# A change to a kernel

A Trainium2 kernel in Tile. Each change is traced through the code before it is run; then its result is given, and at the end why.

## The reference

~~~python
import numpy as np
import jax
import jax.numpy as jnp
def _softmax(x, axis=-1):
    return jax.nn.softmax(x, axis=axis)
def _gelu(x):
    return jax.nn.gelu(x, approximate=True)
def _silu(x):
    return jax.nn.silu(x)
def _sigmoid(x):
    return jax.nn.sigmoid(x)
def _layernorm(x, axis=-1, eps=1e-5):
    m = jnp.mean(x, axis=axis, keepdims=True)
    v = jnp.var(x, axis=axis, keepdims=True)
    return (x - m) / jnp.sqrt(v + eps)
def _scatter_add(tgt, idx, src, axis=0):
    return tgt.at[idx].add(src)
def _segment_sum(src, seg, n):
    return jax.ops.segment_sum(src, seg, n)
kernel_name = 'mk_conv_preact_d2_conv_nchw256_d268d0'
def setup_inputs(seed: int = 0):
    np.random.seed(seed)
    _w = jnp.asarray
    def _rec_inputs():
        import jax
        import jax.numpy as jnp
        _gk = jax.random.key(seed)
        x = 7.22e-05 + 1 * jax.random.normal(jax.random.fold_in(_gk, 1), (32, 256, 32, 32), jnp.float32)
        return x
    x = _rec_inputs()
    def _L0_conv_setup():
        import jax, jax.numpy as jnp
        import numpy as np
        EXP_BITS = 5
        MAN_BITS = 10
        STRIDE = 1
        PAD = 1
        def float_quantize(x, exp_bits=EXP_BITS, man=MAN_BITS):
            emax = 2 ** (exp_bits - 1) - 1
            emin = 1 - emax
            ax = jnp.abs(x)
            e = jnp.floor(jnp.log2(jnp.where(ax > 0, ax, 1.0)))
            e = jnp.clip(e, emin, emax)
            scale = jnp.exp2(e - man)
            q = jnp.round(x / scale) * scale
            maxval = (2.0 - 2.0 ** (-man)) * 2.0 ** emax
            q = jnp.clip(q, -maxval, maxval)
            return jnp.where(ax > 0, q, jnp.zeros_like(x))
        def quant_gemm(a, b):
            return float_quantize(float_quantize(a) @ float_quantize(b))
        def _unfold(x, kh, kw):
            p = jax.lax.conv_general_dilated_patches(x, (kh, kw), (STRIDE, STRIDE), [(PAD, PAD), (PAD, PAD)])
            B, CK, Ho, Wo = p.shape
            a = p.reshape(B, CK, Ho * Wo).transpose(0, 2, 1)
            return (a, Ho, Wo)
        key = jax.random.key(seed)
        k1, k2, k3 = jax.random.split(key, 3)
        B, C, H, W = (32, 256, 32, 32)
        O, K = (256, 3)
        fan_in = C * K * K
        bound = 1.0 / np.sqrt(fan_in)
        x = jax.random.normal(k1, (B, C, H, W), dtype=jnp.float32)
        weight = jax.random.uniform(k2, (O, C, K, K), dtype=jnp.float32, minval=-bound, maxval=bound)
        bias = jax.random.uniform(k3, (O,), dtype=jnp.float32, minval=-bound, maxval=bound)
        return {'x': x, 'weight': weight, 'bias': bias}
    _L0_conv_all = _L0_conv_setup()
    _L0_conv_in = {k: v for k, v in _L0_conv_all.items() if k in ('weight', 'bias', )}
    del _L0_conv_all
    def _L1_conv_setup():
        import jax, jax.numpy as jnp
        import numpy as np
        K = 7
        PAD = 3
        G = 16
        GC = 16
        BN_EPS = 1e-05
        key = jax.random.key(seed)
        ks = jax.random.split(key, 6)
        C = 256
        Cr = C // 4
        O2 = K * K * G
        x = jax.random.normal(ks[0], (4, C, 56, 56), dtype=jnp.float32)
        w1 = jax.random.normal(ks[1], (Cr, C), dtype=jnp.float32) * (1.0 / np.sqrt(C))
        bn_gamma = jnp.ones((Cr,), dtype=jnp.float32)
        bn_beta = jnp.zeros((Cr,), dtype=jnp.float32)
        bn_mean = jax.random.normal(ks[2], (Cr,), dtype=jnp.float32) * 0.1
        bn_var = jax.random.uniform(ks[3], (Cr,), dtype=jnp.float32, minval=0.5, maxval=1.5)
        w2 = jax.random.normal(ks[4], (O2, Cr), dtype=jnp.float32) * (1.0 / np.sqrt(Cr))
        b2 = jnp.zeros((O2,), dtype=jnp.float32)
        return {'x': x, 'w1': w1, 'bn_gamma': bn_gamma, 'bn_beta': bn_beta, 'bn_mean': bn_mean, 'bn_var': bn_var, 'w2': w2, 'b2': b2}
    _L1_conv_all = _L1_conv_setup()
    _L1_conv_in = {k: v for k, v in _L1_conv_all.items() if k in ('w1', 'bn_gamma', 'bn_beta', 'bn_mean', 'bn_var', 'w2', 'b2', )}
    del _L1_conv_all
    return {
        "x": x,
        "L0_conv_weight": _L0_conv_in["weight"],
        "L0_conv_bias": _L0_conv_in["bias"],
        "L1_conv_w1": _L1_conv_in["w1"],
        "L1_conv_bn_gamma": _L1_conv_in["bn_gamma"],
        "L1_conv_bn_beta": _L1_conv_in["bn_beta"],
        "L1_conv_bn_mean": _L1_conv_in["bn_mean"],
        "L1_conv_bn_var": _L1_conv_in["bn_var"],
        "L1_conv_w2": _L1_conv_in["w2"],
        "L1_conv_b2": _L1_conv_in["b2"],
    }
def reference(x, L0_conv_weight, L0_conv_bias, L1_conv_w1, L1_conv_bn_gamma, L1_conv_bn_beta, L1_conv_bn_mean, L1_conv_bn_var, L1_conv_w2, L1_conv_b2):
    import jax
    import jax.numpy as jnp
    def _L0_conv_ref(x, weight, bias):
        import jax, jax.numpy as jnp
        import numpy as np
        EXP_BITS = 5
        MAN_BITS = 10
        STRIDE = 1
        PAD = 1
        def float_quantize(x, exp_bits=EXP_BITS, man=MAN_BITS):
            emax = 2 ** (exp_bits - 1) - 1
            emin = 1 - emax
            ax = jnp.abs(x)
            e = jnp.floor(jnp.log2(jnp.where(ax > 0, ax, 1.0)))
            e = jnp.clip(e, emin, emax)
            scale = jnp.exp2(e - man)
            q = jnp.round(x / scale) * scale
            maxval = (2.0 - 2.0 ** (-man)) * 2.0 ** emax
            q = jnp.clip(q, -maxval, maxval)
            return jnp.where(ax > 0, q, jnp.zeros_like(x))
        def quant_gemm(a, b):
            return float_quantize(float_quantize(a) @ float_quantize(b))
        def _unfold(x, kh, kw):
            p = jax.lax.conv_general_dilated_patches(x, (kh, kw), (STRIDE, STRIDE), [(PAD, PAD), (PAD, PAD)])
            B, CK, Ho, Wo = p.shape
            a = p.reshape(B, CK, Ho * Wo).transpose(0, 2, 1)
            return (a, Ho, Wo)
        B = x.shape[0]
        O, C, kh, kw = weight.shape
        a, Ho, Wo = _unfold(x, kh, kw)
        a2 = a.reshape(B * Ho * Wo, C * kh * kw)
        w2 = weight.reshape(O, -1)
        out = quant_gemm(a2, w2.T) + bias[None, :]
        out = out.reshape(B, Ho * Wo, O).transpose(0, 2, 1)
        return out.reshape(B, O, Ho, Wo)
    def _L1_conv_ref(x, w1, bn_gamma, bn_beta, bn_mean, bn_var, w2, b2):
        import jax, jax.numpy as jnp
        import numpy as np
        K = 7
        PAD = 3
        G = 16
        GC = 16
        BN_EPS = 1e-05
        b, C, H, W = x.shape
        y = jnp.einsum('oc,bchw->bohw', w1, x)
        scale = bn_gamma * jax.lax.rsqrt(bn_var + BN_EPS)
        y = jax.nn.relu(y * scale[None, :, None, None] + (bn_beta - bn_mean * scale)[None, :, None, None])
        w = jnp.einsum('oc,bchw->bohw', w2, y) + b2[None, :, None, None]
        w = w.reshape(b, G, K * K, H, W)
        xp = jnp.pad(x, ((0, 0), (0, 0), (PAD, PAD), (PAD, PAD)))
        patches = jnp.stack([xp[:, :, i:i + H, j:j + W] for i in range(K) for j in range(K)], axis=2)
        patches = patches.reshape(b, G, GC, K * K, H, W)
        out = jnp.einsum('bgkhw,bgckhw->bgchw', w, patches)
        return out.reshape(b, C, H, W)
    def _gn(v, G=32, eps=1e-5):
        B_, C_, H_, W_ = v.shape
        g = v.reshape(B_, G, C_ // G, H_, W_)
        m = jnp.mean(g, axis=(2, 3, 4), keepdims=True)
        s = jnp.var(g, axis=(2, 3, 4), keepdims=True)
        return ((g - m) / jnp.sqrt(s + eps)).reshape(v.shape)
    def _ln_c(v, eps=1e-6):
        m = jnp.mean(v, axis=1, keepdims=True)
        s = jnp.var(v, axis=1, keepdims=True)
        return (v - m) / jnp.sqrt(s + eps)
    def _ln_t(v, eps=1e-5):
        m = jnp.mean(v, axis=-1, keepdims=True)
        s = jnp.var(v, axis=-1, keepdims=True)
        return (v - m) / jnp.sqrt(s + eps)
    def _to_tokens(v):
        B_, C_, H_, W_ = v.shape
        return v.reshape(B_, C_, H_ * W_).transpose(0, 2, 1)
    def _from_tokens(t, like):
        B_, C_, H_, W_ = like.shape
        return t.transpose(0, 2, 1).reshape(B_, C_, H_, W_)
    x = x + _L0_conv_ref(_gn(x), L0_conv_weight, L0_conv_bias)
    x = x + _L1_conv_ref(_gn(x), L1_conv_w1, L1_conv_bn_gamma, L1_conv_bn_beta, L1_conv_bn_mean, L1_conv_bn_var, L1_conv_w2, L1_conv_b2)
    return x
~~~

## The kernel

This version passes the check below.

~~~python
from contextlib import ExitStack
import concourse.bass as bass
import concourse.tile as tile
from concourse import mybir
from concourse.masks import make_identity
from concourse._compat import with_exitstack
F16 = mybir.dt.float16
F32 = mybir.dt.float32
AF = mybir.ActivationFunctionType
ALU = mybir.AluOpType
P = 128
B, C, H, W = 32, 256, 32, 32
N = H * W
NT = 512
RT = NT // W
CH = C // P
K0, PAD0 = 3, 1
H0 = H + 2 * PAD0
K1, PAD1 = 7, 3
H1 = H + 2 * PAD1
TAPS = K1 * K1
CR = 64
G = 16
PE_EVERY = 4
GC = C // G
GN = 8
GN_EPS = 1e-5
BN_EPS = 1e-5
F16_MAX = 65504.0
@with_exitstack
def tile_quant_conv_then_involution(
    ctx: ExitStack,
    tc: tile.TileContext,
    x: bass.AP,
    w0: bass.AP,
    bias0: bass.AP,
    w1: bass.AP,
    bn_gamma: bass.AP,
    bn_beta: bass.AP,
    bn_mean: bass.AP,
    bn_var: bass.AP,
    w2: bass.AP,
    b2: bass.AP,
    out: bass.AP,
):
    nc = tc.nc
    PSUM = bass.MemoryType.PSUM
    const = ctx.enter_context(tc.tile_pool(name="const", bufs=1))
    xpool = ctx.enter_context(tc.tile_pool(name="xpool", bufs=3))
    x1pool = ctx.enter_context(tc.tile_pool(name="x1pool", bufs=2))
    small = ctx.enter_context(tc.tile_pool(name="small", bufs=2))
    prodp = ctx.enter_context(tc.tile_pool(name="prodp", bufs=6))
    work = ctx.enter_context(tc.tile_pool(name="work", bufs=2))
    ps_w = ctx.enter_context(tc.tile_pool(name="ps_w", bufs=2, space=PSUM))
    ps_acc = ctx.enter_context(tc.tile_pool(name="ps_acc", bufs=1, space=PSUM))
    ps_m = ctx.enter_context(tc.tile_pool(name="ps_m", bufs=2, space=PSUM))
    def load_x(b):
        xt = xpool.tile([P, CH, N], F32, tag="x", name=f"x_{b}")
        nc.sync.dma_start(xt, x[b].rearrange("(h p) n -> p h n", p=P))
        return xt
    def rsqrt(v, shape, tag):
        s = small.tile(shape, F32, tag=f"{tag}_s", name=f"{tag}_s")
        nc.scalar.activation(s, v, AF.Sqrt)
        r = small.tile(shape, F32, tag=f"{tag}_r", name=f"{tag}_r")
        nc.vector.reciprocal(r, s)
        t = small.tile(shape, F32, tag=f"{tag}_t", name=f"{tag}_t")
        nc.vector.tensor_mul(t, r, r)
        nc.vector.tensor_mul(t, t, v)
        nc.vector.tensor_scalar(t, t, -0.5, 1.5, ALU.mult, ALU.add)
        o = small.tile(shape, F32, tag=f"{tag}_o", name=f"{tag}_o")
        nc.vector.tensor_mul(o, r, t)
        return o
    x_tiles = {b: load_x(b) for b in range(2)}
    avg = const.tile([P, P], F32, name="avg")
    nc.gpsimd.memset(avg, 1.0 / GN)
    avg_g = avg.rearrange("p (g r) -> p g r", r=GN)
    for base, mult, step in ((0, 1, -GN), (GN - 1, -1, GN)):
        nc.gpsimd.affine_select(
            out=avg_g,
            in_=avg_g,
            compare_op=ALU.is_ge,
            fill=0.0,
            base=base,
            pattern=[[step, P // GN], [0, GN]],
            channel_multiplier=mult,
        )
    ident = const.tile([P, P], F32, name="ident")
    make_identity(nc, ident)
    xq_pad = [const.tile([P, CH, H0, H0], F16, name=f"xq_{i}") for i in range(2)]
    xn_pad = [const.tile([P, CH, H1, H1], F32, name=f"xn_{i}") for i in range(2)]
    for t in (*xq_pad, *xn_pad):
        nc.gpsimd.memset(t, 0.0)
    wq = const.tile([P, CH, K0 * K0, C], F16, name="wq")
    w2x = const.tile([P, TAPS, G, GC], F32, name="w2x")
    with tc.tile_pool(name="stage", bufs=2) as stage:
        for kh in range(CH):
            wf = stage.tile([P, K0 * K0, C], F32, tag="wf", name=f"wf_{kh}")
            nc.scalar.dma_start(wf, w0[kh * P : (kh + 1) * P])
            nc.vector.tensor_scalar(wq[:, kh], wf, F16_MAX, -F16_MAX, ALU.min, ALU.max)
        w2s = stage.tile([P, TAPS, G], F32, tag="w2s", name="w2s", bufs=1)
        for r in range(2):
            nc.scalar.dma_start(w2s[r * CR : (r + 1) * CR], w2)
        nc.gpsimd.tensor_copy(
            w2x.rearrange("p k g c -> p (k g) c"),
            w2s.rearrange("p k g -> p (k g)").unsqueeze(2).to_broadcast([P, TAPS * G, GC]),
        )
    bias_sb = const.tile([P, CH], F32, name="bias_sb")
    nc.sync.dma_start(bias_sb, bias0.rearrange("(h p) -> p h", p=P))
    w1_sb = const.tile([P, CH, CR], F32, name="w1_sb")
    nc.sync.dma_start(w1_sb, w1.rearrange("(h p) o -> p h o", p=P))
    b2_sb = const.tile([P, CH, TAPS], F32, name="b2_sb")
    for g in range(G):
        h, r = divmod(g * GC, P)
        nc.sync.dma_start(b2_sb[r : r + GC, h, :], b2[g].partition_broadcast(GC))
    bn = const.tile([P, 4], F32, name="bn")
    for i, v in enumerate((bn_gamma, bn_beta, bn_mean, bn_var)):
        for r in range(2):
            nc.scalar.dma_start(bn[r * CR : (r + 1) * CR, i : i + 1], v.unsqueeze(1))
    bn_ve = const.tile([P, 1], F32, name="bn_ve")
    nc.vector.tensor_scalar(bn_ve, bn[:, 3:4], BN_EPS, None, ALU.add)
    bn_r = rsqrt(bn_ve, [P, 1], "bn")
    bn_scale = const.tile([P, 1], F32, name="bn_scale")
    nc.vector.tensor_mul(bn_scale, bn[:, 0:1], bn_r)
    bn_shift = const.tile([P, 1], F32, name="bn_shift")
    nc.vector.tensor_mul(bn_shift, bn[:, 2:3], bn_scale)
    nc.vector.tensor_sub(bn_shift, bn[:, 1:2], bn_shift)
    def group_norm(src, dst, pad):
        st = small.tile([P, CH, N // NT, 6], F32, tag="st", name="st")
        mv = small.tile([P, CH, 2], F32, tag="mv", name="mv")
        for h in range(CH):
            for s in range(N // NT):
                nc.vector.bn_stats(st[:, h, s, :], src[:, h, s * NT : (s + 1) * NT])
            nc.vector.bn_aggr(mv[:, h, :], st[:, h].rearrange("p s k -> p (s k)"))
            yield
        pm = ps_m.tile([P, NT], F32, tag="m", name="pm")
        nc.tensor.matmul(pm[:, :CH], avg, mv[:, :, 0], start=True, stop=True)
        mean = small.tile([P, CH], F32, tag="mean", name="mean")
        nc.vector.tensor_copy(mean, pm[:, :CH])
        yield
        d = small.tile([P, CH], F32, tag="d", name="d")
        nc.vector.tensor_sub(d, mv[:, :, 0], mean)
        nc.vector.tensor_mul(d, d, d)
        nc.vector.tensor_add(d, d, mv[:, :, 1])
        pv = ps_m.tile([P, NT], F32, tag="m", name="pv")
        nc.tensor.matmul(pv[:, :CH], avg, d, start=True, stop=True)
        yield
        ve = small.tile([P, CH], F32, tag="ve", name="ve")
        nc.vector.tensor_scalar(ve, pv[:, :CH], GN_EPS, None, ALU.add)
        rstd = rsqrt(ve, [P, CH], "gn")
        yield
        for h in range(CH):
            nc.vector.tensor_scalar(
                dst[:, h, pad : pad + H, pad : pad + W],
                src[:, h].rearrange("p (r c) -> p r c", c=W),
                mean[:, h : h + 1],
                rstd[:, h : h + 1],
                ALU.subtract,
                ALU.mult,
            )
        yield
    def front(b, state):
        xt = x_tiles.pop(b)
        xq, xn = xq_pad[b % 2], xn_pad[b % 2]
        yield from group_norm(xt, xq, PAD0)
        x1 = x1pool.tile([P, CH, N], F32, tag="x1", name=f"x1_{b}")
        for nt in range(N // NT):
            for mh in range(CH):
                pc = ps_m.tile([P, NT], F32, tag="m", name="pc")
                n = 0
                for kh in range(CH):
                    for i in range(K0):
                        for j in range(K0):
                            nc.tensor.matmul(
                                pc,
                                wq[:, kh, i * K0 + j, mh * P : (mh + 1) * P],
                                xq[:, kh, nt * RT + i : nt * RT + i + RT, j : j + W],
                                start=n == 0,
                                stop=n == CH * K0 * K0 - 1,
                            )
                            n += 1
                        yield
                q = work.tile([P, NT], F16, tag="q", name="q")
                nc.vector.tensor_scalar(q, pc, F16_MAX, -F16_MAX, ALU.min, ALU.max)
                cols = slice(nt * NT, (nt + 1) * NT)
                nc.vector.scalar_tensor_tensor(
                    x1[:, mh, cols], q, bias_sb[:, mh : mh + 1], xt[:, mh, cols], ALU.add, ALU.add
                )
                yield
        yield from group_norm(x1, xn, PAD1)
        py = ps_m.tile([P, NT], F32, tag="m", name="py")
        for nt in range(N // NT):
            r0 = PAD1 + nt * RT
            for kh in range(CH):
                nc.tensor.matmul(
                    py[nt * CR : (nt + 1) * CR, :],
                    w1_sb[:, kh, :],
                    xn[:, kh, r0 : r0 + RT, PAD1 : PAD1 + W],
                    start=kh == 0,
                    stop=kh == CH - 1,
                )
        y = work.tile([P, NT], F32, tag="y", name=f"y_{b}")
        nc.scalar.activation(y, py, AF.Relu, bias=bn_shift, scale=bn_scale)
        state[b] = (x1, xn, y)
        yield
    def involution(b, x1, xn, y, step):
        assert (TAPS - 1) % PE_EVERY == 0 and PE_EVERY > 1
        ot = work.tile([P, CH, N], F32, tag="ot", name=f"ot_{b}")
        for h in range(CH):
            acc = ps_acc.tile([P, N], F32, tag="acc", name="acc")
            accg = work.tile([P, N], F32, tag="accg", name="accg")
            for k in range(TAPS):
                i, j = divmod(k, K1)
                pw = ps_w.tile([P, N], F32, tag="pw", name="pw")
                for nt in range(N // NT):
                    rows = slice(nt * CR, (nt + 1) * CR)
                    nc.tensor.matmul(
                        pw[:, nt * NT : (nt + 1) * NT],
                        w2x[rows, k, h * P // GC : (h + 1) * P // GC, :].rearrange("p g c -> p (g c)"),
                        y[rows, :],
                        start=True,
                        stop=True,
                    )
                prod = accg if k == 1 else prodp.tile([P, N], F32, tag="prod", name="prod")
                nc.vector.scalar_tensor_tensor(
                    prod.rearrange("p (r c) -> p r c", c=W),
                    pw.rearrange("p (r c) -> p r c", c=W),
                    b2_sb[:, h, k : k + 1],
                    xn[:, h, i : i + H, j : j + W],
                    ALU.add,
                    ALU.mult,
                )
                if k % PE_EVERY == 0:
                    for nt in range(N // NT):
                        cols = slice(nt * NT, (nt + 1) * NT)
                        nc.tensor.matmul(acc[:, cols], ident, prod[:, cols], start=k == 0, stop=k == TAPS - 1)
                elif k > 1:
                    nc.gpsimd.tensor_tensor(accg, accg, prod, ALU.add)
                step()
            nc.vector.tensor_tensor(ot[:, h], acc, accg, ALU.add)
            nc.gpsimd.tensor_tensor(ot[:, h], ot[:, h], x1[:, h], ALU.add)
        nc.scalar.dma_start(out[b].rearrange("(h p) n -> p h n", p=P), ot)
    state = {}
    for _ in front(0, state):
        pass
    for b in range(B):
        if b + 2 < B:
            x_tiles[b + 2] = load_x(b + 2)
        ahead = front(b + 1, state) if b + 1 < B else iter(())
        involution(b, *state.pop(b), lambda: next(ahead, None))
        for _ in ahead:
            pass
_OUT = (B, C, H, W)
def kernel(**inputs):
    import numpy as np
    import concourse.bacc as bacc
    from concourse.bass_utils import run_bass_kernel_spmd
    v = {name: np.asarray(a) for name, a in inputs.items()}
    laid_out = {
        "x": v["x"].reshape(B, C, N),
        "w0": v["L0_conv_weight"].transpose(1, 2, 3, 0).reshape(C, K0 * K0, C),
        "bias0": v["L0_conv_bias"],
        "w1": v["L1_conv_w1"].T,
        "bn_gamma": v["L1_conv_bn_gamma"],
        "bn_beta": v["L1_conv_bn_beta"],
        "bn_mean": v["L1_conv_bn_mean"],
        "bn_var": v["L1_conv_bn_var"],
        "w2": v["L1_conv_w2"].reshape(G, TAPS, CR).transpose(2, 1, 0),
        "b2": v["L1_conv_b2"].reshape(G, TAPS),
    }
    nc = bacc.Bacc("TRN2", target_bir_lowering=False, num_devices=1)
    arrays, args = {}, []
    for name, a in laid_out.items():
        a = np.ascontiguousarray(a)
        arrays[f"in_{name}"] = a
        args.append(nc.dram_tensor(f"in_{name}", a.shape, mybir.dt.from_np(a.dtype), kind="ExternalInput").ap())
    args.append(nc.dram_tensor("out_0", (B, C, N), F32, kind="ExternalOutput").ap())
    with tile.TileContext(nc) as tc:
        tile_quant_conv_then_involution(tc, *args)
    r = run_bass_kernel_spmd(nc, [arrays], core_ids=[0])
    return r.results[0]["out_0"].reshape(_OUT)
~~~

## The check

Each version is built for the chip and then run in the instruction-level simulator with its race detector on. The run must end, and the outputs must be finite and agree with the reference within bounds. A version can fail by a data race, a semaphore race, a deadlock, NaN or inf, wrong values, a read of memory that it has not written, or a refusal by the build. The simulator fills memory that was never written with NaN and refuses most reads of bytes that still belong to an earlier tile. Tile gives a tile its slot at its first write; tiles of one tag take their slots in the order in which the code first writes them, while other ready work may be reordered; a deadlock over slots is found when the kernel is built.

## Change 1, to the kernel above

~~~diff
--- before.py
+++ after.py
@@ -17,16 +17,22 @@
 K0, PAD0 = 3, 1
 H0 = H + 2 * PAD0
 K1, PAD1 = 7, 3
-H1 = H + 2 * PAD1
 TAPS = K1 * K1
 CR = 64
 G = 16
-PE_EVERY = 4
 GC = C // G
 GN = 8
 GN_EPS = 1e-5
 BN_EPS = 1e-5
 F16_MAX = 65504.0
+Q = 4
+COLS = (tuple(range(0, 4)), tuple(range(4, 7)))
+DI = ((0, 4), (4, 7))
+BR = 8
+NB = H // BR
+T = 4
+HALF = H // 2
+XR = HALF + 2 * PAD1
 @with_exitstack
 def tile_quant_conv_then_involution(
     ctx: ExitStack,
@@ -40,19 +46,17 @@
     bn_mean: bass.AP,
     bn_var: bass.AP,
     w2: bass.AP,
-    b2: bass.AP,
     out: bass.AP,
 ):
     nc = tc.nc
     PSUM = bass.MemoryType.PSUM
     const = ctx.enter_context(tc.tile_pool(name="const", bufs=1))
     xpool = ctx.enter_context(tc.tile_pool(name="xpool", bufs=3))
-    x1pool = ctx.enter_context(tc.tile_pool(name="x1pool", bufs=2))
     small = ctx.enter_context(tc.tile_pool(name="small", bufs=2))
-    prodp = ctx.enter_context(tc.tile_pool(name="prodp", bufs=6))
     work = ctx.enter_context(tc.tile_pool(name="work", bufs=2))
+    dram = ctx.enter_context(tc.tile_pool(name="dram", bufs=2, space=bass.MemoryType.DRAM))
     ps_w = ctx.enter_context(tc.tile_pool(name="ps_w", bufs=2, space=PSUM))
-    ps_acc = ctx.enter_context(tc.tile_pool(name="ps_acc", bufs=1, space=PSUM))
+    ps_acc = ctx.enter_context(tc.tile_pool(name="ps_acc", bufs=2, space=PSUM))
     ps_m = ctx.enter_context(tc.tile_pool(name="ps_m", bufs=2, space=PSUM))
     def load_x(b):
         xt = xpool.tile([P, CH, N], F32, tag="x", name=f"x_{b}")
@@ -86,83 +90,96 @@
         )
     ident = const.tile([P, P], F32, name="ident")
     make_identity(nc, ident)
-    xq_pad = [const.tile([P, CH, H0, H0], F16, name=f"xq_{i}") for i in range(2)]
-    xn_pad = [const.tile([P, CH, H1, H1], F32, name=f"xn_{i}") for i in range(2)]
-    for t in (*xq_pad, *xn_pad):
-        nc.gpsimd.memset(t, 0.0)
+    shift = []
+    for v, cols in enumerate(COLS):
+        s = const.tile([P, W], F32, name=f"shift_{v}")
+        nc.gpsimd.memset(s, 0.0)
+        for q, dj in enumerate(cols):
+            rows = s[q * W : (q + 1) * W]
+            nc.gpsimd.affine_select(
+                out=rows,
+                in_=rows,
+                compare_op=ALU.not_equal,
+                fill=1.0,
+                base=PAD1 - dj,
+                pattern=[[-1, W]],
+                channel_multiplier=1,
+            )
+        shift.append(s)
+    xq = const.tile([P, CH, H0, H0], F16, name="xq")
+    nc.gpsimd.memset(xq, 0.0)
+    xpix = [const.tile([P, XR, C], F32, name=f"xpix_{i}") for i in range(2)]
+    nc.gpsimd.memset(xpix[0][:, :PAD1], 0.0)
+    nc.gpsimd.memset(xpix[1][:, XR - PAD1 :], 0.0)
+    y_pad = [const.tile([CR + 1, H, W + 2 * PAD1], F32, name=f"y_{i}") for i in range(2)]
+    for t in y_pad:
+        nc.gpsimd.memset(t[:CR], 0.0)
+        nc.gpsimd.memset(t[CR:], 1.0)
     wq = const.tile([P, CH, K0 * K0, C], F16, name="wq")
-    w2x = const.tile([P, TAPS, G, GC], F32, name="w2x")
     with tc.tile_pool(name="stage", bufs=2) as stage:
         for kh in range(CH):
             wf = stage.tile([P, K0 * K0, C], F32, tag="wf", name=f"wf_{kh}")
             nc.scalar.dma_start(wf, w0[kh * P : (kh + 1) * P])
             nc.vector.tensor_scalar(wq[:, kh], wf, F16_MAX, -F16_MAX, ALU.min, ALU.max)
-        w2s = stage.tile([P, TAPS, G], F32, tag="w2s", name="w2s", bufs=1)
-        for r in range(2):
-            nc.scalar.dma_start(w2s[r * CR : (r + 1) * CR], w2)
-        nc.gpsimd.tensor_copy(
-            w2x.rearrange("p k g c -> p (k g) c"),
-            w2s.rearrange("p k g -> p (k g)").unsqueeze(2).to_broadcast([P, TAPS * G, GC]),
-        )
+    w2_sb = const.tile([CR + 1, K1, K1 * G], F32, name="w2_sb")
+    nc.scalar.dma_start(w2_sb, w2)
     bias_sb = const.tile([P, CH], F32, name="bias_sb")
     nc.sync.dma_start(bias_sb, bias0.rearrange("(h p) -> p h", p=P))
     w1_sb = const.tile([P, CH, CR], F32, name="w1_sb")
     nc.sync.dma_start(w1_sb, w1.rearrange("(h p) o -> p h o", p=P))
-    b2_sb = const.tile([P, CH, TAPS], F32, name="b2_sb")
-    for g in range(G):
-        h, r = divmod(g * GC, P)
-        nc.sync.dma_start(b2_sb[r : r + GC, h, :], b2[g].partition_broadcast(GC))
-    bn = const.tile([P, 4], F32, name="bn")
+    bn = const.tile([CR, 4], F32, name="bn")
     for i, v in enumerate((bn_gamma, bn_beta, bn_mean, bn_var)):
-        for r in range(2):
-            nc.scalar.dma_start(bn[r * CR : (r + 1) * CR, i : i + 1], v.unsqueeze(1))
-    bn_ve = const.tile([P, 1], F32, name="bn_ve")
+        nc.scalar.dma_start(bn[:, i : i + 1], v.unsqueeze(1))
+    bn_ve = const.tile([CR, 1], F32, name="bn_ve")
     nc.vector.tensor_scalar(bn_ve, bn[:, 3:4], BN_EPS, None, ALU.add)
-    bn_r = rsqrt(bn_ve, [P, 1], "bn")
-    bn_scale = const.tile([P, 1], F32, name="bn_scale")
+    bn_r = rsqrt(bn_ve, [CR, 1], "bn")
+    bn_scale = const.tile([CR, 1], F32, name="bn_scale")
     nc.vector.tensor_mul(bn_scale, bn[:, 0:1], bn_r)
-    bn_shift = const.tile([P, 1], F32, name="bn_shift")
+    bn_shift = const.tile([CR, 1], F32, name="bn_shift")
     nc.vector.tensor_mul(bn_shift, bn[:, 2:3], bn_scale)
     nc.vector.tensor_sub(bn_shift, bn[:, 1:2], bn_shift)
-    def group_norm(src, dst, pad):
+    prodp = ctx.enter_context(tc.tile_pool(name="prodp", bufs=3))
+    def group_norm(src, dst):
         st = small.tile([P, CH, N // NT, 6], F32, tag="st", name="st")
         mv = small.tile([P, CH, 2], F32, tag="mv", name="mv")
         for h in range(CH):
             for s in range(N // NT):
                 nc.vector.bn_stats(st[:, h, s, :], src[:, h, s * NT : (s + 1) * NT])
+                yield
             nc.vector.bn_aggr(mv[:, h, :], st[:, h].rearrange("p s k -> p (s k)"))
-            yield
+        yield
         pm = ps_m.tile([P, NT], F32, tag="m", name="pm")
         nc.tensor.matmul(pm[:, :CH], avg, mv[:, :, 0], start=True, stop=True)
+        yield
         mean = small.tile([P, CH], F32, tag="mean", name="mean")
         nc.vector.tensor_copy(mean, pm[:, :CH])
-        yield
         d = small.tile([P, CH], F32, tag="d", name="d")
         nc.vector.tensor_sub(d, mv[:, :, 0], mean)
         nc.vector.tensor_mul(d, d, d)
         nc.vector.tensor_add(d, d, mv[:, :, 1])
+        yield
         pv = ps_m.tile([P, NT], F32, tag="m", name="pv")
         nc.tensor.matmul(pv[:, :CH], avg, d, start=True, stop=True)
         yield
         ve = small.tile([P, CH], F32, tag="ve", name="ve")
         nc.vector.tensor_scalar(ve, pv[:, :CH], GN_EPS, None, ALU.add)
+        yield
         rstd = rsqrt(ve, [P, CH], "gn")
+        off = small.tile([P, CH], F32, tag="off", name="off")
+        nc.vector.scalar_tensor_tensor(off, mean, -1.0, rstd, ALU.mult, ALU.mult)
         yield
         for h in range(CH):
-            nc.vector.tensor_scalar(
-                dst[:, h, pad : pad + H, pad : pad + W],
+            nc.scalar.activation(
+                dst(h),
                 src[:, h].rearrange("p (r c) -> p r c", c=W),
-                mean[:, h : h + 1],
-                rstd[:, h : h + 1],
-                ALU.subtract,
-                ALU.mult,
+                AF.Identity,
+                bias=off[:, h : h + 1],
+                scale=rstd[:, h : h + 1],
             )
         yield
-    def front(b, state):
-        xt = x_tiles.pop(b)
-        xq, xn = xq_pad[b % 2], xn_pad[b % 2]
-        yield from group_norm(xt, xq, PAD0)
-        x1 = x1pool.tile([P, CH, N], F32, tag="x1", name=f"x1_{b}")
+    def front(b):
+        xt = x_tiles[b]
+        yield from group_norm(xt, lambda h: xq[:, h, PAD0 : PAD0 + H, PAD0 : PAD0 + W])
         for nt in range(N // NT):
             for mh in range(CH):
                 pc = ps_m.tile([P, NT], F32, tag="m", name="pc")
@@ -181,73 +198,174 @@
                         yield
                 q = work.tile([P, NT], F16, tag="q", name="q")
                 nc.vector.tensor_scalar(q, pc, F16_MAX, -F16_MAX, ALU.min, ALU.max)
+                qb = work.tile([P, NT], F32, tag="qb", name="qb")
+                nc.scalar.activation(qb, q, AF.Identity, bias=bias_sb[:, mh : mh + 1])
                 cols = slice(nt * NT, (nt + 1) * NT)
-                nc.vector.scalar_tensor_tensor(
-                    x1[:, mh, cols], q, bias_sb[:, mh : mh + 1], xt[:, mh, cols], ALU.add, ALU.add
-                )
+                nc.gpsimd.tensor_tensor(xt[:, mh, cols], qb, xt[:, mh, cols], ALU.add)
                 yield
-        yield from group_norm(x1, xn, PAD1)
-        py = ps_m.tile([P, NT], F32, tag="m", name="py")
+        xn = work.tile([P, CH, N], F32, tag="xn", name=f"xn_{b}", bufs=1)
+        yield from group_norm(xt, lambda h: xn[:, h].rearrange("p (r c) -> p r c", c=W))
+        xt4 = work.tile([P, H // 4, C], F32, tag="xt4", name=f"xt4_{b}", bufs=1)
+        for r in range(0, H // 4, 2):
+            pt = ps_m.tile([P, 2, C], F32, tag="m", name="pt")
+            for s in range(2):
+                for h in range(CH):
+                    nc.tensor.transpose(
+                        pt[:, s, h * P : (h + 1) * P], xn[:, h, (r + s) * P : (r + s + 1) * P], ident
+                    )
+            nc.scalar.copy(xt4[:, r : r + 2], pt)
+            yield
+        xd = dram.tile([W, H, C], F32, tag="xd", name=f"xd_{b}")
+        for i in range(4):
+            nc.sync.dma_start(xd[:, i::4, :], xt4[i * W : (i + 1) * W])
+        for i in range(2):
+            for q in range(Q):
+                dst = xpix[i][q * W : (q + 1) * W]
+                if i == 0:
+                    nc.sync.dma_start(dst[:, PAD1:], xd[:, : XR - PAD1, :])
+                else:
+                    nc.sync.dma_start(dst[:, : XR - PAD1], xd[:, H - (XR - PAD1) :, :])
         for nt in range(N // NT):
-            r0 = PAD1 + nt * RT
+            py = ps_m.tile([P, NT], F32, tag="m", name="py")
             for kh in range(CH):
                 nc.tensor.matmul(
-                    py[nt * CR : (nt + 1) * CR, :],
+                    py[:CR],
                     w1_sb[:, kh, :],
-                    xn[:, kh, r0 : r0 + RT, PAD1 : PAD1 + W],
+                    xn[:, kh, nt * NT : (nt + 1) * NT],
                     start=kh == 0,
                     stop=kh == CH - 1,
                 )
-        y = work.tile([P, NT], F32, tag="y", name=f"y_{b}")
-        nc.scalar.activation(y, py, AF.Relu, bias=bn_shift, scale=bn_scale)
-        state[b] = (x1, xn, y)
-        yield
-    def involution(b, x1, xn, y, step):
-        assert (TAPS - 1) % PE_EVERY == 0 and PE_EVERY > 1
-        ot = work.tile([P, CH, N], F32, tag="ot", name=f"ot_{b}")
+            nc.scalar.activation(
+                y_pad[b % 2][:CR, nt * RT : (nt + 1) * RT, PAD1 : PAD1 + W],
+                py[:CR].rearrange("p (r c) -> p r c", c=W),
+                AF.Relu,
+                bias=bn_shift,
+                scale=bn_scale,
+            )
+            yield
+    def weights(b, k, v):
+        pw = ps_w.tile([P, 2, NT], F32, tag="pw", name="pw")
+        for r in range(BR):
+            for q, dj in enumerate(COLS[v]):
+                s = 2 * PAD1 - dj
+                o = (r % 4) * K1 * G
+                nc.tensor.matmul(
+                    pw[q * W : (q + 1) * W, r // 4, o : o + K1 * G],
+                    y_pad[b % 2][:, k * BR + r, s : s + W],
+                    w2_sb[:, dj, :],
+                    start=True,
+                    stop=True,
+                )
+        return pw
+    def rows_of(k, v, r0, nr, d0, d1, pw):
+        p = W * len(COLS[v])
+        half, first = divmod(k * BR, HALF)
+        src = xpix[half]
+        n = (d1 - d0) * G
+        xin = bass.AP(
+            tensor=src.tensor,
+            offset=src[:p, first + r0 + d0, 0:1].offset,
+            ap=[src[:p].ap[0], [C, nr], [GC, n], [1, GC]],
+        )
+        o = (r0 % 4) * K1 * G
+        win = (
+            pw[:p, r0 // 4, o : o + nr * K1 * G]
+            .rearrange("p (r m) -> p r m", r=nr)[:, :, d0 * G : d1 * G]
+        )
+        return p, xin, win
+    def products(b, k, v, d, pw, pool_rows):
+        d0, d1 = DI[d]
+        n = (d1 - d0) * G
+        prods = {}
+        for r0, nr, tag in ((0, 4, "pa"), (4, 2, "pb"), (6, 2, "pc")):
+            p, xin, win = rows_of(k, v, r0, nr, d0, d1, pw)
+            pt = prodp.tile([P, nr, d1 - d0, C], F32, tag=tag, name=tag, bufs=2 if nr == 4 else 3)
+            o = pt[:p].rearrange("p r d (g c) -> p r (d g) c", c=GC)
+            if r0 >= pool_rows:
+                ws = work.tile([P, nr, n], F32, tag="ws", name="ws", bufs=3)
+                nc.scalar.copy(ws[:p], win)
+                nc.gpsimd.tensor_tensor(
+                    o, ws[:p].unsqueeze(3).to_broadcast([p, nr, n, GC]), xin, ALU.mult
+                )
+            else:
+                nc.vector.tensor_tensor(o, win.unsqueeze(3).to_broadcast([p, nr, n, GC]), xin, ALU.mult)
+            for t in range(r0 // 2, (r0 + nr) // 2):
+                prods[t] = pt[:, 2 * t - r0 : 2 * t - r0 + 2]
+        return prods
+    def sums(acc, v, d, prods):
+        d0, d1 = DI[d]
+        p = W * len(COLS[v])
+        for i in range(d0, d1):
+            for t in range(T):
+                nc.tensor.matmul(
+                    acc[t * W : (t + 1) * W, :],
+                    shift[v][:p],
+                    prods[t][:p, :, i - d0, :],
+                    start=v == 0 and i == 0,
+                    stop=v == len(COLS) - 1 and i == K1 - 1,
+                )
+    def finish(b, k, acc):
+        ob = work.tile([P, 2, C], F32, tag="ob", name="ob")
+        nc.scalar.copy(ob, acc.rearrange("p (r c) -> p r c", c=C))
+        yield
+        po = ps_m.tile([P, CH, T, 2, W], F32, tag="m", name="po")
         for h in range(CH):
-            acc = ps_acc.tile([P, N], F32, tag="acc", name="acc")
-            accg = work.tile([P, N], F32, tag="accg", name="accg")
-            for k in range(TAPS):
-                i, j = divmod(k, K1)
-                pw = ps_w.tile([P, N], F32, tag="pw", name="pw")
-                for nt in range(N // NT):
-                    rows = slice(nt * CR, (nt + 1) * CR)
-                    nc.tensor.matmul(
-                        pw[:, nt * NT : (nt + 1) * NT],
-                        w2x[rows, k, h * P // GC : (h + 1) * P // GC, :].rearrange("p g c -> p (g c)"),
-                        y[rows, :],
-                        start=True,
-                        stop=True,
-                    )
-                prod = accg if k == 1 else prodp.tile([P, N], F32, tag="prod", name="prod")
-                nc.vector.scalar_tensor_tensor(
-                    prod.rearrange("p (r c) -> p r c", c=W),
-                    pw.rearrange("p (r c) -> p r c", c=W),
-                    b2_sb[:, h, k : k + 1],
-                    xn[:, h, i : i + H, j : j + W],
-                    ALU.add,
-                    ALU.mult,
-                )
-                if k % PE_EVERY == 0:
-                    for nt in range(N // NT):
-                        cols = slice(nt * NT, (nt + 1) * NT)
-                        nc.tensor.matmul(acc[:, cols], ident, prod[:, cols], start=k == 0, stop=k == TAPS - 1)
-                elif k > 1:
-                    nc.gpsimd.tensor_tensor(accg, accg, prod, ALU.add)
-                step()
-            nc.vector.tensor_tensor(ot[:, h], acc, accg, ALU.add)
-            nc.gpsimd.tensor_tensor(ot[:, h], ot[:, h], x1[:, h], ALU.add)
-        nc.scalar.dma_start(out[b].rearrange("(h p) n -> p h n", p=P), ot)
-    state = {}
-    for _ in front(0, state):
-        pass
-    for b in range(B):
-        if b + 2 < B:
-            x_tiles[b + 2] = load_x(b + 2)
-        ahead = front(b + 1, state) if b + 1 < B else iter(())
-        involution(b, *state.pop(b), lambda: next(ahead, None))
-        for _ in ahead:
+            for r in range(2):
+                nc.tensor.transpose(po[:, h, :, r, :], ob[:, r, h * P : (h + 1) * P], ident)
+        yield
+        xt = x_tiles[b]
+        cols = slice(k * BR * W, (k + 1) * BR * W)
+        nc.vector.tensor_tensor(
+            xt[:, :, cols], po.rearrange("p h t r j -> p h (t r j)"), xt[:, :, cols], ALU.add
+        )
+        if k == NB - 1:
+            nc.scalar.dma_start(out[b].rearrange("(h p) n -> p h n", p=P), xt)
+            x_tiles.pop(b)
+        yield
+    groups = [(b, k, v) for b in range(B) for k in range(NB) for v in range(len(COLS))]
+    with tc.manual_schedule():
+        for _ in front(0):
+            pass
+        ahead = iter(())
+        ending = iter(())
+        pw = weights(*groups[0])
+        last = None
+        acc = None
+        def sum_last():
+            nonlocal last, acc, ending
+            if last is None:
+                return
+            (b, k, v), d, prods = last
+            if (v, d) == (0, 0):
+                acc = ps_acc.tile([P, NT], F32, tag="acc", name="acc")
+            sums(acc, v, d, prods)
+            last = None
+            if (v, d) == (len(COLS) - 1, len(DI) - 1):
+                ending = finish(b, k, acc)
+        for n, (b, k, v) in enumerate(groups):
+            if (k, v) == (0, 0):
+                for _ in ahead:
+                    pass
+                if b + 2 < B:
+                    x_tiles[b + 2] = load_x(b + 2)
+                ahead = front(b + 1) if b + 1 < B else iter(())
+            if (k, v) == (NB - 1, len(COLS) - 1):
+                for _ in ahead:
+                    pass
+            now = pw
+            for d in range(len(DI)):
+                prods = products(b, k, v, d, now, 4 if (v, d) == (1, 0) else 6)
+                if d == 0 and n + 1 < len(groups):
+                    pw = weights(*groups[n + 1])
+                for _ in range(2):
+                    next(ahead, None)
+                sum_last()
+                last = (b, k, v), d, prods
+                next(ending, None)
+                for _ in range(2):
+                    next(ahead, None)
+        sum_last()
+        for _ in ending:
             pass
 _OUT = (B, C, H, W)
 def kernel(**inputs):
@@ -255,6 +373,8 @@
     import concourse.bacc as bacc
     from concourse.bass_utils import run_bass_kernel_spmd
     v = {name: np.asarray(a) for name, a in inputs.items()}
+    w2 = v["L1_conv_w2"].reshape(G, K1, K1, CR).transpose(3, 2, 1, 0).reshape(CR, K1, K1 * G)
+    b2 = v["L1_conv_b2"].reshape(G, K1, K1).transpose(2, 1, 0).reshape(1, K1, K1 * G)
     laid_out = {
         "x": v["x"].reshape(B, C, N),
         "w0": v["L0_conv_weight"].transpose(1, 2, 3, 0).reshape(C, K0 * K0, C),
@@ -264,8 +384,7 @@
         "bn_beta": v["L1_conv_bn_beta"],
         "bn_mean": v["L1_conv_bn_mean"],
         "bn_var": v["L1_conv_bn_var"],
-        "w2": v["L1_conv_w2"].reshape(G, TAPS, CR).transpose(2, 1, 0),
-        "b2": v["L1_conv_b2"].reshape(G, TAPS),
+        "w2": np.concatenate([w2, b2]),
     }
     nc = bacc.Bacc("TRN2", target_bir_lowering=False, num_devices=1)
     arrays, args = {}, []
~~~

### Trace

1. The diff, in order.
   - Constants: `H1` and `PE_EVERY` go. `COLS`, `DI`, `BR=8`, `NB=4`, `T=4`, `HALF=16`, `XR=22` arrive.
   - Pools: `x1pool` goes, a DRAM pool arrives, `ps_acc` has 2 bufs, and `prodp` opens after `stage` with tags pa/pb/pc.
   - Constant tiles: `shift`, a single `xq`, `xpix[0..1]`, `y_pad[0..1]` with a row of ones, `w2_sb` [65,7,112], and `bn` on 64 partitions.
   - `group_norm`: normalises through ScalarE with `off`, and has more yields.
   - `front`: in-place `xt`, `xn`, transposes into `xt4`, DRAM `xd`, DMAs into `xpix`, and `py` per half into `y_pad[b % 2]`.
   - `weights`, `products`, `sums`, `finish`: the new involution, with pixel columns on partitions.
   - Driver: `tc.manual_schedule()`, groups (b,k,v), `ahead`, `ending`, `last`.
   - Host: `w2` and `b2` are concatenated.

2. SBUF bytes per partition.
   - const: avg and ident 1024, shift 256, xq 4640 (padded), xpix 45056, y_pad 9728, wq 9216, w2_sb 3136, w1_sb 512, five small tiles 160. Total 73728.
   - small: 512 x 2 = 1024. xpool: 24576.
   - work: q 2048, qb 4096, xn 8192, xt4 8192, ws 1536, ob 4096. Total 28160.
   - prodp: 32768 + 24576 + 24576 = 81920.
   - The sum is 209408 against about 212,800, so about 3,400 bytes remain.

3. PSUM: `pw` [P,2,512] fp32 is 2 banks x 2, `acc` is 1 x 2, and tag m is 1 x 2. That makes 8 banks, all that exist. In `pw`, o reaches 3*112 = 336, and 336+112 = 448 stays inside a bank.

4. Does `start=True` on several slices of one `pw` bank lose data? The Trainium skill (PSUM) says the first-matmul flag clears bits and not data, and each slice is a single matmul. In `acc`, the four t outputs start at partitions 0, 32, 64 and 96, which are different quadrants, so each has its own start at v=0, i=0. No partial sum is lost.

5. Is the column arithmetic right? `shift` has its one where p + 3 - dj - j = 0, so p = j+dj-3. `weights` reads `y_pad` at s+p = 6-dj+p, which is pixel p+3-dj = j. Image pixel p meets the weight of output pixel j, as the reference asks. For edge pixels the missing p contributes nothing, which is zero padding.

6. Rows: `xt4` partition i*32+col, slot m holds row 4m+i, and `xd[:, i::4, :]` receives exactly that. `xpix[0][:, 3:]` gets rows 0..18, and `xpix[1][:, :19]` gets rows 13..31, so index 0 is row 13 = 16-3. For k=3, `divmod(24,16)` gives half 1, first 8, the window of row 24-3 = 21. The pad rows are zeroed. For v=1, p=96 bounds every read of `pw` and `prods`, so the unwritten last quadrant is untouched.

7. Operands: GpSimd reads `ws`, `xin`, `qb` and `xt`, all SBUF; `nc.scalar.copy(ws[:p], win)` brings the PSUM part over. VectorE takes one PSUM tensor (`win` or `po`). The matmul row of ones is `nc.gpsimd.memset(t[CR:], 1.0)` at partition 64, multiplying the `b2` row.

8. Slot rotation. `products` writes pa for step n before `sum_last()` reads step n-1: two live, two bufs. `pw` for n+1 is written while `now` is read: two live. `acc` for k+1 is first written at (v0,d1), one step after `nc.scalar.copy(ob, acc...)`. Tag m has at most one `front` tile and one `po` live. These fit.

9. `xpool` has 3 bufs. At b=1, group (0,0), `load_x(3)` is written before `sum_last()` and `finish(0,3)` touch x_0, so x_0 to x_3 are four tiles. Is it a cycle? The load sits on the sync queue and waits for x_0's last readers: PE sums, a ScalarE copy, PE transposes, a VectorE add and a ScalarE-queue DMA. None of those needs x_3 or a later sync DMA; group (1,0,0) uses `xpix` filled earlier. With queues running independently the wait is met. What `tc.manual_schedule()` does with a slot released later in the code is not printed, so this stays an open risk.

10. When are the single `xpix` buffers rewritten? The yields of `front`: `group_norm` 4+7 = 11, conv 4*(6+1) = 28, `group_norm` 11, and four `pt` trips, giving 54. The 55th `next` runs the `xd` and `xpix` DMAs. Each d trip calls `next(ahead)` four times, so a group makes 8 calls. Group index 6, (k=3,v=0), covers calls 49..56; call 55 falls in d=1 after `sum_last()`.

11. Who reads `xpix` after that? Group index 7 is (b,3,1). Even if the count in step 10 were off, its trip begins with
    `if (k, v) == (NB - 1, len(COLS) - 1): for _ in ahead: pass`
    which exhausts `front(b+1)` before `products(b, k, v, d, now, ...)`. That front executes `nc.sync.dma_start(dst[:, : XR - PAD1], xd[:, H - (XR - PAD1) :, :])` with `dst = xpix[i][...]`, where i is the half of the image and not the batch parity. The following products take `src = xpix[half]` with half=1. In code order the write of batch b+1 precedes the read for batch b, so dependency tracking preserves that order and delivers the new image.

12. Trips: for b=0, groups 0..6 read image 0; group 7 reads image 1 with image 0's weights from `pw`. The same holds for b=1..30. For b=31, `ahead` is empty and the result is right. The damage is taps dj=4,5,6 of output rows 24..31: three of seven tap columns in a quarter of the image. Inputs are unit-normalised and independent between images, so the error is as large as the involution term. It stays finite.

13. `y_pad` is indexed by `b % 2`, so `weights(b+1,0,0)` in group 7 reads the drained parity while older weights are already in `pw`. `xq` is single, but after its setup memset its readers and writers all lie inside successive fronts. Neither repeats the `xpix` fault.

14. Weighing: the `xpix` overwrite follows from code order on every schedule and yields finite wrong output. The four x tiles in three slots could stop the build earlier if manual scheduling is strictly global, but the printed lines show no cycle between queues. The forecast is wrong values, with a slot deadlock as the alternative.

Verdict before the run: it gives wrong values (chance of passing: 4 in 100).

### Result

The version gave wrong values.

~~~text
output 0 (32, 256, 32, 32): relative error 4.243e-01 (under 2e-2 is asked for); farthest at (7, 142, 28, 4): 17.710786819458008 for -14.618734359741211
~~~

## Trying a fix

Steps 10 to 12 found this fault. The relative error of 4.243e-01 is finite, and the farthest element (7, 142, 28, 4) lies in row 28, inside rows 24..31. A repair must refill `xpix[1]` after group 7's last products; `xpix[0]` and the `y_pad` part may stay in `front`.

~~~diff
--- before.py
+++ after.py
@@ -219,11 +219,8 @@
         for i in range(4):
             nc.sync.dma_start(xd[:, i::4, :], xt4[i * W : (i + 1) * W])
-        for i in range(2):
-            for q in range(Q):
-                dst = xpix[i][q * W : (q + 1) * W]
-                if i == 0:
-                    nc.sync.dma_start(dst[:, PAD1:], xd[:, : XR - PAD1, :])
-                else:
-                    nc.sync.dma_start(dst[:, : XR - PAD1], xd[:, H - (XR - PAD1) :, :])
+        for q in range(Q):
+            dst = xpix[0][q * W : (q + 1) * W]
+            nc.sync.dma_start(dst[:, PAD1:], xd[:, : XR - PAD1, :])
+        lower[b] = xd
         for nt in range(N // NT):
             py = ps_m.tile([P, NT], F32, tag="m", name="py")
@@ -244,4 +241,10 @@
             )
             yield
+    lower = {}
+    def load_lower(b):
+        xd = lower.pop(b)
+        for q in range(Q):
+            dst = xpix[1][q * W : (q + 1) * W]
+            nc.sync.dma_start(dst[:, : XR - PAD1], xd[:, H - (XR - PAD1) :, :])
     def weights(b, k, v):
         pw = ps_w.tile([P, 2, NT], F32, tag="pw", name="pw")
@@ -347,4 +350,5 @@
                 for _ in ahead:
                     pass
+                load_lower(b)
                 if b + 2 < B:
                     x_tiles[b + 2] = load_x(b + 2)
~~~

Each refill of `xpix[1]` now follows both product calls of group (b-1,3,1) in code order and precedes its first read at k=2. `xpix[0]` is refilled at call 55, after its last reader in k=1. `xd` is read before the next front writes one. The refill waits on the sync queue only for earlier products, so no new cycle appears. SBUF and PSUM totals stay unchanged. A smaller hidden numerical fault is the remaining risk. Chance of passing: 93 in 100.

The patched version passed the check.

The pass confirms that moving the `xpix[1]` refill cures the fault; the patched version was not run on a chip. It gives up half 1's early load, and `load_lower(b)` could also stand later, before k=2. The sentence that a repair must refill `xpix[1]` after group 7's last products holds for a single buffer: one `xpix[1]` per image parity would also keep the images apart, but it needs 22528 more bytes per partition where about 3,400 remain. Two forecast phrases need correcting: "Each refill" leaves out image 0, which has no earlier group, and "waits on the sync queue only for earlier products" leaves out the `xd` writes that the refill reads.

## Why change 1 failed

Dependency tracking keeps the order in which the code writes accesses; it does not know which image a buffer should hold, so an early refill raises no race. Before the change, `xn_pad[b % 2]` gave each image in flight its own tile. A chip executing the changed order would compute the same wrong sums, though that was not run.

The trace in hindsight. The forecast was right. Steps 10 and 11 decided it, and step 12's band holds the reported row. Step 9 left open what `tc.manual_schedule()` does with a fourth x tile in three slots; the failing version was built and ran to its outputs, and the patched version keeps `load_x(b + 2)` in that group, so that doubt is settled for the build and the simulator. Step 9's list of x_0's last readers is too long: only the VectorE add and the output DMA touch x_0, while the PE sums, the ScalarE copy and the PE transposes come before them in the chain. The SBUF sum of 209408 bytes recounts correctly.

To carry over. When a generator prepares the next image ahead of time, count its yields against the calls per group, find where it is drained, and check that each single-buffered tile it refills has had its last reader written first. An index such as `xpix[i]` may name a part of one image and give no double buffering across images.
